# A change to a kernel

A Trainium2 kernel in Tile for eight cores. Each change is traced through the code before it is run; then its result is given, and at the end why.

## The inputs

From the reference program:

~~~python
kernel_name = 'mk_adj_preln_d4_adj_r2_e67ba2'
~~~

The reference program's inputs, by name, type and shape, before any split over the cores:

~~~text
x: bfloat16 [4096, 128]
adj: bfloat16 [4096, 4096]
L0_gnn_W1: bfloat16 [128, 256]
L0_gnn_b1: bfloat16 [256]
L0_gnn_W2: bfloat16 [256, 128]
L0_gnn_b2: bfloat16 [128]
L1_gnn_beta: bfloat16 [1]
L2_gnn_W: bfloat16 [2, 128, 64]
L2_gnn_a_self: bfloat16 [2, 64]
L2_gnn_a_neigh: bfloat16 [2, 64]
L2_gnn_bias: bfloat16 [128]
L3_gnn_W: bfloat16 [4, 128, 128]
L3_gnn_a_src: bfloat16 [4, 128]
L3_gnn_a_tgt: bfloat16 [4, 128]
~~~

## The kernel

This version passes the check below. Parts that the changes do not touch are left out, as marked.

~~~python
from contextlib import ExitStack
from concourse import mybir
import concourse.bass as bass
import concourse.kernels.custom_comms.mesh as mesh
F32 = mybir.dt.float32
BF = mybir.dt.bfloat16
F16 = mybir.dt.float16
A = mybir.AluOpType
AF = mybir.ActivationFunctionType
X = mybir.AxisListType.X
ET = mybir.EngineType
G = [list(range(8))]
STAGE = 4
THETA0 = 4.8828122e-4
NEG = 1e9
def input_shard_spec():
    s8 = ("core_a", "core_b", "hbm")
    return {"adj": (s8, None), "x": (s8, None)}
def kernel(tc, ins, outs):
    nc = tc.nc
    V, S, T, P = nc.vector, nc.scalar, nc.tensor, nc.gpsimd
    def gather(out, in_):
        mesh.tile_mesh_allgather_device(tc, out, in_, "R p f -> S p R f", replica_groups=G)
    class Fill:
        def __init__(self):
            self.q = []
        def __call__(self, n=1):
            for _ in range(min(n, len(self.q))):
                self.q.pop(0)()
    with ExitStack() as stk:
# ... lines 31 to 36 left out
        R0, R1, R2, R3, R4 = [big.tile([128, 16384], BF, name="R%d" % i) for i in range(5)]
        Lall = gp.tile([128, 8, 512], F16, name="Lall", tag="ga")
# ... lines 39 to 45 left out
        def load(eng, r):
            eng.dma_start(out=adjn[:, r], in_=adjd[:, :, r * 512:(r + 1) * 512])
        for r in range(3):
            load(nc.sync, r)
        W1b = R2[:, 0:256]
        W2b = R2[:, 256:512].rearrange("p (k d) -> p k d", k=2)
        b1 = lp.tile([1, 256], BF, name="b1")
        b2 = lp.tile([1, 128], BF, name="b2")
        beta = sb.tile([128, 1], F32, name="beta")
        bias2 = sb.tile([128, 128], F32, name="bias2")
        Wc2 = sb.tile([128, 2, 64], BF, name="Wc2")
        av2 = R2[:, 1024:1280].rearrange("p (k h d) -> p k h d", k=2, h=2)
        W3 = sb.tile([128, 4, 128], BF, name="W3")
        av3 = R2[:, 1280:2304].rearrange("p (k h d) -> p k h d", k=2, h=4)
        idf = sb.tile([128, 128], F32, name="idf")
# ... lines 61 to 63 left out
        P.dma_start(out=b1[:], in_=ins["L0_gnn_b1"].rearrange("(o f) -> o f", o=1))
        P.dma_start(out=b2[:], in_=ins["L0_gnn_b2"].rearrange("(o d) -> o d", o=1))
        P.dma_start(out=beta[:], in_=ins["L1_gnn_beta"][:].partition_broadcast(128))
        P.dma_start(out=bias2[:], in_=ins["L2_gnn_bias"][:].partition_broadcast(128))
        ones1 = sb.tile([128, 128], F32, name="ones1")
        V.memset(ones1[:], 1.0)
        epsln = sb.tile([128, 1], F32, name="epsln")
        V.memset(epsln[:], 1e-5)
        bad = sb.tile([128, 4], F32, name="bad")
        epsn = sb.tile([128, 1], F32, name="epsn")
        V.memset(epsn[:], 1e-7)
        idb = sb.tile([128, 128], BF, name="idb")
        id9 = sb.tile([128, 128], BF, name="id9")
        SEL = sb.tile([128, 512], BF, name="SEL")
        SPL = sb.tile([128, 4, 32], BF, name="SPL")
        RB = sb.tile([128, 2, 4, 32], BF, name="RB")
        wa2 = sb.tile([128, 4], F32, name="wa2")
        wa3 = sb.tile([128, 8], F32, name="wa3")
        junk = sb.tile([128, 128], F32, name="junk")
        junka = sb.tile([128, 128], F32, name="junka")
        Xr = sb.tile([128, 4, 128], F32, name="Xr")
        Q = sb.tile([128, 4, 128], F32, name="Q")
        rs = sb.tile([128, 4], F32, name="rs")
        def weights_dot(out, w, a):
            V.tensor_tensor_reduce(out=junk[:, 0:w.shape[-1]], in0=w, in1=a, scale=1.0, scalar=0.0,
                                   op0=A.mult, op1=A.add, accum_out=out)
        def small(name, shape=(128, 4)):
            return wk.tile(list(shape), F32, name=name)
        def dot4(out, in0, in1, scale):
            for b in range(4):
                V.tensor_tensor_reduce(out=junk[:], in0=in0(b), in1=in1(b), scale=scale, scalar=0.0,
                                       op0=A.mult, op1=A.add, accum_out=out[:, b:b + 1])
        def stats(src, parts=None):
            st, mv, lv = small("st", (128, 4, 6)), small("mv", (128, 4, 2)), small("lv")
            for b in range(4):
                if parts is None:
                    V.bn_stats(out=st[:, b, :], in_=src[:, b, :])
            for b in range(4):
                V.bn_aggr(out=mv[:, b, :], in_=st[:, b, :] if parts is None else parts[:, b])
            S.activation(out=lv[:], in_=mv[:, :, 1], func=AF.Ln, bias=epsln[:])
            S.activation(out=rs[:], in_=lv[:], func=AF.Exp, scale=-0.5)
            for b in range(4):
                V.tensor_scalar(out=Q[:, b, :], in0=src[:, b, :], scalar1=mv[:, b, 0:1], scalar2=0.0,
                                op0=A.subtract, op1=A.max)
        def sumsq_q(lo):
            ss = small("ssq")
            for b in range(2):
                S.activation(out=junka[:, lo:], in_=Q[:, b + 2, lo:], func=AF.Square, accum_out=ss[:, b + 2:b + 3])
            for b in range(2):
                V.tensor_tensor_reduce(out=junk[:, lo:], in0=Q[:, b, lo:], in1=Q[:, b, lo:], scale=1.0, scalar=0.0,
                                       op0=A.mult, op1=A.add, accum_out=ss[:, b:b + 1])
            return ss
        def split3(dst, src, shape):
            r = wk.tile(shape, F32, name="sp%d" % shape[1])
            V.tensor_copy(out=dst[0], in_=src)
            V.tensor_tensor(out=r[:], in0=src, in1=dst[0], op=A.subtract)
            V.tensor_copy(out=dst[1], in_=r[:])
            V.tensor_tensor(out=dst[2], in0=r[:], in1=dst[1], op=A.subtract)
        def tt(out, a, b, op):
            V.tensor_tensor(out=out[:], in0=a[:], in1=b[:], op=op)
        def log_gain(ss, name, between=None):
            lg, g = small(name + "l"), small(name)
            V.tensor_scalar(out=lg[:], in0=ss[:], scalar1=1e-14, scalar2=None, op0=A.max)
            S.activation(out=lg[:], in_=lg[:], func=AF.Ln)
            S.activation(out=g[:], in_=lg[:], func=AF.Exp, scale=-0.5)
            if between:
                between()
            V.tensor_scalar(out=g[:], in0=g[:], scalar1=THETA0, scalar2=1.0, op0=A.mult, op1=A.max)
            return g
        adjT = R1[:].rearrange("p (c i) -> p c i", i=512)
        EA = R2[:].rearrange("p (b r c q) -> p b r c q", b=4, r=8, c=4)
        mt = R4[:, 0:2048].rearrange("p (b j) -> p b j", b=4)
        amax = sb.tile([128, 4], BF, name="amax")
        T0 = sb.tile([128, 4], F32, name="T0")
        ps0 = l0.enter_context(tc.psum_pool(name="ps0", bufs=1))
        yps = [ps0.tile([128, 2, 128], F32, name="yps%d" % k) for k in range(2)]
# ... lines 140 to 142 left out
        def transposes(r):
            for c2 in (2 * r, 2 * r + 1):
                pt = pt0.tile([128, 2, 512], BF, name="pt", tag="pt")
                for k in range(2):
                    bj = (c2 * 2 + k) % 4
                    for b in range(4):
                        T.transpose(pt[:, k, b * 128:(b + 1) * 128],
                                    adjn[:, r, b, bj::4], idb[:])
                (S.copy if c2 % 2 == 0 or r < 2 else V.tensor_copy)(out=adjT[:, c2 * 2:c2 * 2 + 2, :], in_=pt[:])
        def rowmax(r):
            if r == 1:
                V.tensor_tensor(out=mt[:], in0=adjn[:, 0], in1=adjn[:, 1], op=A.max)
            elif r > 1:
                V.tensor_tensor(out=mt[:], in0=mt[:], in1=adjn[:, r], op=A.max)
        V.tensor_copy(out=idb[:], in_=idf[:])
        V.memset(SEL[:], 0.0)
        for t in (SPL, RB):
            P.memset(t[:], 0.0)
        P.memset(SPL[:, :, 6:13], 1.0)
        wp = pt0.tile([128, 512], F32, name="wp", tag="pt")
        for _ in range(5):
            T.matmul(wp[:], lhsT=idb[:], rhs=SEL[:], start=True, stop=True)
        stats(xb)
        ss = sumsq_q(1)
# ... lines 167 to 172 left out
        Lf = lp.tile([128, 4, 128], F32, name="Lf")
        L16 = lp.tile([128, 512], F16, name="L16")
# ... lines 175 to 181 left out
        hold = lp.tile([1, 4], F16, name="hold")
# ... lines 183 to 188 left out
        nc.sync.dma_start(out=W1b, in_=ins["L0_gnn_W1"][:, :])
        nc.sync.dma_start(out=W2b, in_=ins["L0_gnn_W2"].rearrange("(k f) d -> f k d", k=2))
        nc.sync.dma_start(out=Wc2[:], in_=ins["L2_gnn_W"].rearrange("h f d -> f h d"))
        nc.sync.dma_start(out=av2[:, 0], in_=ins["L2_gnn_a_self"].rearrange("h d -> (h d)").partition_broadcast(128))
# ... lines 193 to 196 left out
        def agg(r):
            for bj in range(4):
                c = r * 4 + bj
                for b in range(4):
                    T.matmul(y(b), lhsT=adjT[:, c, b * 128:(b + 1) * 128], rhs=Lall[:, r, bj * 128:(bj + 1) * 128],
                             start=(c == 0 and b % 2 == 0), stop=(c == 31 and b % 2 == 1), skip_group_check=True)
        def exp_adj(k, w=2):
            b, r = divmod(k, 8)
            S.activation(out=EA[:, b, r:r + w].rearrange("p r c q -> p r q c"),
                         in_=adjn[:, r:r + w, b, :].rearrange("p r (q c) -> p r q c", c=4), func=AF.Exp)
        fe = Fill()
        fe.q += [lambda k=k: exp_adj(2 * k) for k in (4, 8, 12, 5, 9, 13, 6, 10, 14, 7, 11, 15)]
        fe.q += [lambda k=k: exp_adj(k, 1) for k in range(8)]
        transposes(0)
        V.tensor_scalar(out=id9[:], in0=idf[:], scalar1=NEG, scalar2=None, op0=A.mult)
# ... lines 212 to 214 left out
        tt(LL, LL, ss0, A.mult)
        V.tensor_copy(out=Xr[:], in_=xb)
        for r in range(1, 3):
            transposes(r)
            rowmax(r)
        wp = pt0.tile([128, 512], F32, name="wp", tag="pt")
        for _ in range(6):
            T.matmul(wp[:], lhsT=idb[:], rhs=SEL[:], start=True, stop=True)
        for g in range(4):
            V.memset(SEL[32 * g:32 * g + 3, :], 1.0)
        for r in range(3, 8):
            for k in ((0, 1), (2,), (3,), (4,), (5,))[r - 3]:
                agg(k)
            transposes(r)
            rowmax(r)
            fe((0, 0, 1, 1, 0)[r - 3])
        agg(6)
        agg(7)
        lt.close()
        arow = sb.tile([128, 512], BF, name="arow")
        ps2 = l0.enter_context(tc.psum_pool(name="ps2", bufs=1))
        DT = adjT
        BT = R3[:].rearrange("p (c i) -> p c i", i=512)
        fv, fa, fm = Fill(), Fill(), Fill()
        order = [0, 2, 4, 6, 8, 10, 12, 14, 1, 3, 5, 7, 9, 11, 13, 15]
        def diff(q):
            sl = slice(q * 2, q * 2 + 2)
            V.tensor_tensor(out=DT[:, sl], in0=adjT[:, sl], in1=arow[:].unsqueeze(1).to_broadcast([128, 2, 512]),
                            op=A.subtract)
            if q in multiplied:
                fa.q.append(lambda: expd(q))
        def expd(q):
            sl = slice(q * 2, q * 2 + 2)
            S.activation(out=BT[:, sl], in_=DT[:, sl], func=AF.Exp, scale=NEG)
        multiplied = [order[n] for n in (1, 3, 5, 6, 8, 9, 11, 12, 14, 15)]
        for n in (1, 3, 5, 6, 8, 9, 0, 2, 4, 11, 7, 10, 12, 13, 14, 15):
            q = order[n]
            fv.q.append(lambda q=q: diff(q))
        def tree(*ws):
            for w in ws:
                V.tensor_tensor(out=mt[:, :, 0:w], in0=mt[:, :, 0:w], in1=mt[:, :, w:2 * w], op=A.max)
        def row_of_max():
            ap_ = ps2.tile([128, 512], F32, name="ap_", tag="ap")
            for b in range(4):
                T.matmul(ap_[:, b * 128:(b + 1) * 128], lhsT=amax[:, b:b + 1].to_broadcast([128, 128]), rhs=idb[:],
                         start=True, stop=True)
            S.copy(out=arow[:], in_=ap_[:])
        wps = ps2.tile([128, 512], F32, name="wps")
        def warm(n, wps=wps):
            for _ in range(n):
                T.matmul(wps[:], lhsT=idb[:], rhs=SEL[:], start=True, stop=True)
        def misc():
            V.tensor_scalar(out=T0[:], in0=amax[:], scalar1=-1.0, scalar2=1.0, op0=A.mult, op1=A.add)
            V.tensor_scalar(out=T0[:], in0=T0[:], scalar1=-1e9, scalar2=None, op0=A.mult)
            for h in range(2):
                V.memset(RB[:, h, :, 3 * h:3 * h + 3], 1.0)
                split3([RB[:, h, :, 9 + k] for k in range(3)], T0[:], [128, 4])
        def dots(k):
            for h in range(2):
                weights_dot(wa2[:, k * 2 + h:k * 2 + h + 1], Wc2[:, h, :], av2[:, k, h, :])
            for h in range(4):
                weights_dot(wa3[:, k * 4 + h:k * 4 + h + 1], W3[:, h, :], av3[:, k, h, :])
        fm.q += [misc] + [lambda k=k: dots(k) for k in range(2)]
        YY, YL = small("YY"), small("YL")
        warm(5)
        for b in range(4):
            S.activation(out=junka[:], in_=y(b), func=AF.Square, accum_out=YY[:, b:b + 1])
        dot4(YL, y, lambda b: Lf[:, b, :], 2.0)
        g2 = log_gain(YY, "g2", lambda: tree(256))
        ss3 = small("ss3")
        tt(ss3, g2, YY, A.mult)
        tt(ss3, ss3, YL, A.add)
        tt(ss3, ss3, g2, A.mult)
        tt(ss3, ss3, LL, A.add)
        V.tensor_scalar(out=ss3[:], in0=ss3[:], scalar1=1e-14, scalar2=None, op0=A.max)
        l3, rn3, n3, ep, em, f3 = [small(k) for k in ("l3", "rn3", "n3", "ep", "em", "f3")]
        S.activation(out=l3[:], in_=ss3[:], func=AF.Ln)
        S.activation(out=n3[:], in_=l3[:], func=AF.Exp, scale=0.5)
        S.activation(out=ep[:], in_=n3[:], func=AF.Exp)
        S.activation(out=em[:], in_=n3[:], func=AF.Exp, scale=-1.0)
        S.activation(out=rn3[:], in_=l3[:], func=AF.Exp, scale=-0.5)
        fe(1)
        Y = lp.tile([128, 4, 128], F32, name="Y")
        for b in range(4):
            V.scalar_tensor_tensor(out=Y[:, b, :], in0=y(b), scalar=g2[:, b:b + 1], in1=Lf[:, b, :],
                                   op0=A.mult, op1=A.add)
        tt(f3, ep, em, A.subtract)
        V.scalar_tensor_tensor(out=f3[:], in0=f3[:], scalar=0.5, in1=rn3[:], op0=A.mult, op1=A.mult)
        tt(ep, ep, em, A.add)
        for b in range(4):
            if b < 2:
                V.tensor_scalar(out=Y[:, b, :], in0=Y[:, b, :], scalar1=f3[:, b:b + 1], scalar2=None, op0=A.mult)
            else:
                S.activation(out=Y[:, b, :], in_=Y[:, b, :], func=AF.Copy, scale=f3[:, b:b + 1])
        V.tensor_scalar(out=Y[:, :, 0], in0=ep[:], scalar1=0.5, scalar2=None, op0=A.mult)
        fT = [lp.tile([128, 512], BF, name="fT%d" % k) for k in range(2)]
        t1 = [lp.tile([128, 2, 512], BF, name="t1%d" % k) for k in range(2)]
        with tc.psum_pool(name="ps1", bufs=1) as ps1:
            warm(12)
            op_ = ps1.tile([128, 512], F32, name="op_")
            w1p = [ps1.tile([128, 512], F32, name="w1p0"), None]
            for b in range(4):
                T.transpose(op_[:, b * 128:(b + 1) * 128], Y[:, b, :], idf[:])
            S.copy(out=fT[0][:], in_=op_[:])
            V.tensor_tensor(out=fT[1][:], in0=op_[:], in1=fT[0][:], op=A.subtract)
            tree(128, 64, 32)
            V.tensor_reduce(out=amax[:], in_=mt[:, :, 0:32], axis=X, op=A.max)
            row_of_max()
            fv(3)
            w1p[1] = ps2.tile([128, 512], F32, name="w1p1", tag="ap")
            tp = [ps1.tile([128, 2, 128], F32, name="tp%d" % k) for k in range(2)]
            for k in range(2):
                T.matmul(w1p[k][:], lhsT=b1[:, k * 128:(k + 1) * 128], rhs=SEL[0:1, :], start=True, stop=False)
            for b in range(4):
                T.matmul(tp[b // 2][:, b % 2, :], lhsT=SEL[0:1, 0:128], rhs=b2[:], start=(b % 2 == 0), stop=False,
                         skip_group_check=True)
            for p in range(2):
                for k in range(2):
                    T.matmul(w1p[k][:], lhsT=W1b[:, k * 128:(k + 1) * 128], rhs=fT[p][:], start=False, stop=(p == 1))
            for k in range(2):
                S.activation(out=t1[0][:, k, :], in_=w1p[k][:], func=AF.Relu)
                V.scalar_tensor_tensor(out=t1[1][:, k, :], in0=w1p[k][:], scalar=0.0, in1=t1[0][:, k, :],
                                       op0=A.max, op1=A.subtract)
            for k in range(2):
                for p in range(2):
                    for b in range(4):
                        T.matmul(tp[b // 2][:, b % 2, :], lhsT=t1[p][:, k, b * 128:(b + 1) * 128], rhs=W2b[:, k, :],
                                 start=False, stop=(k == 1 and p == 1), skip_group_check=True)
            fa(1)
            for k in range(2):
                V.tensor_tensor(out=Xr[:, 2 * k:2 * k + 2], in0=Xr[:, 2 * k:2 * k + 2], in1=tp[k][:], op=A.add)
        def finish(check=None, tail=None):
            ob = [sb.tile([128, 256], BF, name="ob%d" % k) for k in range(2)]
            oall = gp.tile([128, 2, 8, 256], BF, name="oall", tag="ga")
            def collect(tail=None):
                with tc.collective(replica_groups=G, shared_outs=[oall[:, 0], oall[:, 1]], sems=2) as cc:
                    incs = []
                    if tail:
                        tail(ob)
                    for k in range(2):
                        if not tail:
                            V.tensor_copy(out=ob[k][:], in_=Xr[:, 2 * k:2 * k + 2].rearrange("p b d -> p (b d)"))
                        incs.append(cc.remote_dma_broadcast_einops(oall[:, k], ob[k][:], remote_sem=cc.sems[k],
                                                                   repeat="R p f -> S p R f"))
                    for k in range(2):
                        cc.wait_inc(cc.sems[k], incs[k], acquire=[oall[:, k]])
                ov = outs[0].rearrange("(r p k b) d -> p r k (b d)", r=8, k=2, b=2)
                nc.sync.dma_start(out=ov[:, :, 0], in_=oall[:, 0])
                nc.scalar.dma_start(out=ov[:, :, 1], in_=oall[:, 1])
            collect(tail)
            if check:
                check(collect)
        X0 = ctx(tc.tile_pool(name="dram", bufs=1, space=bass.MemoryType.DRAM)).tile([128, 512], F32, name="X0")
        nc.sync.dma_start(out=X0[:], in_=Xr[:].rearrange("p b d -> p (b d)"))
        if STAGE == 1:
            fv(99)
            fm(9)
            fa(99)
            return finish()
        l0.close()
        l1 = ctx(ExitStack())
        lp = l1.enter_context(tc.sbuf_pool(name="l1", bufs=1))
        stats(Xr)
        ssn = sumsq_q(0)
        tt(r2_, rs, rs, A.mult)
# ... lines 380 to 382 left out
        S.activation(out=rnn[:], in_=rnn[:], func=AF.Exp, scale=-0.5)
        h1 = lp.tile([128, 4, 130], BF, name="h1")
        V.memset(h1[:, :, 128:130], 1.0)
        tt(rnn, rnn, rs, A.mult)
        xh = lp.tile([128, 4, 128], BF, name="xh")
        for b in range(2):
            V.tensor_scalar(out=xh[:, b, :], in0=Q[:, b, :], scalar1=rnn[:, b:b + 1], scalar2=None, op0=A.mult)
        for b in range(2, 4):
            S.activation(out=xh[:, b, :], in_=Q[:, b, :], func=AF.Copy, scale=rnn[:, b:b + 1])
        for b in range(4):
            S.activation(out=h1[:, b, 0:128], in_=Q[:, b, :], func=AF.Copy, scale=rs[:, b:b + 1])
        fa(2)
        xT = lp.tile([128, 512], BF, name="xT")
        xTb = lp.tile([128, 512], BF, name="xTb")
        betc = sb.tile([128, 1], F32, name="betc")
        with tc.psum_pool(name="ps3", bufs=1) as ps3:
            xp = ps3.tile([128, 512], BF, name="xp")
            wps = ps3.tile([128, 512], F32, name="wps1")
            warm(14, wps)
            for b in range(4):
                T.transpose(xp[:, b * 128:(b + 1) * 128], xh[:, b, :], idb[:])
            V.tensor_copy(out=xT[:], in_=xp[:])
            V.tensor_scalar(out=betc[:], in0=beta[:], scalar1=-20.0, scalar2=20.0, op0=A.max, op1=A.min)
            V.tensor_scalar(out=xTb[:], in0=xp[:], scalar1=betc[:], scalar2=None, op0=A.mult)
            warm(10, wps)
        xbuf = gp.tile([128, 2, 8, 256], BF, name="xbuf", tag="ga")
        hbuf = gp.tile([128, 2, 8, 260], BF, name="hbuf", tag="ga")
        xTa, h1a = [[t[:, k] for k in range(2)] for t in (xbuf, hbuf)]
        h1f = h1[:].rearrange("p b d -> p (b d)")
        with tc.collective(replica_groups=G, shared_outs=xTa + h1a, sems=4) as cc:
            incs = []
            for k, (o, i) in enumerate(((xTa[0], xT[:, 0:256]), (h1a[0], h1f[:, 0:260]),
                                        (xTa[1], xT[:, 256:512]), (h1a[1], h1f[:, 260:520]))):
                incs.append((cc.sems[k], cc.remote_dma_broadcast_einops(
                    o, i, remote_sem=cc.sems[k], repeat="R p f -> S p R f"), o))
            for sem, inc, o in incs:
                cc.wait_inc(sem, inc, acquire=[o])
        V.tensor_reduce(out=bad[:, 0:1], in_=ssn[:], axis=X, op=A.min)
        V.tensor_scalar(out=bad[:, 0:1], in0=bad[:, 0:1], scalar1=1e-2, scalar2=None, op0=A.is_lt)
        V.tensor_scalar(out=bad[:, 1:2], in0=beta[:], scalar1=beta[:], scalar2=400.0, op0=A.mult, op1=A.is_gt)
        for _ in range(3):
            fv(3)
            fa(1)
        fe(1)
        PT = R4[:].rearrange("p (c i) -> p c i", i=512)
        rec = small("rec")
        with tc.psum_pool(name="pc", bufs=3) as pc, tc.psum_pool(name="po", bufs=1) as po:
            o1 = [po.tile([128, 2, 130], F32, name="o1%d" % k) for k in range(2)]
            def cosine(n):
                c2 = order[n]
                r, e = divmod(c2, 2)
                cp = pc.tile([128, 2, 512], F32, name="cp")
                for k in range(2):
                    T.matmul(cp[:, k, :], lhsT=xTa[e][:, r, k * 128:(k + 1) * 128], rhs=xTb[:], start=True,
                             stop=c2 in multiplied)
                if c2 not in multiplied:
                    for k in range(2):
                        T.matmul(cp[:, k, :], lhsT=id9[:], rhs=DT[:, c2 * 2 + k, :], start=False, stop=True)
                sl = slice(c2 * 2, c2 * 2 + 2)
                S.activation(out=PT[:, sl], in_=cp[:], func=AF.Exp)
                if c2 in multiplied:
                    V.tensor_tensor(out=PT[:, sl], in0=PT[:, sl], in1=BT[:, sl], op=A.mult)
                fv(1)
                if n in (2, 3, 5, 7):
                    fa(1)
                if n in (7, 10, 13):
                    fm(1)
            def mix(n):
                c2 = order[n]
                r, e = divmod(c2, 2)
                for k in range(2):
                    for b in range(4):
                        T.matmul(o1[b // 2][:, b % 2, 0:129], lhsT=PT[:, c2 * 2 + k, b * 128:(b + 1) * 128],
                                 rhs=h1a[e][:, r, k * 130:k * 130 + 129], start=(n == 0 and k == 0 and b % 2 == 0),
                                 stop=(n == 15 and k == 1 and b % 2 == 1), skip_group_check=True)
# ... lines 458 to 465 left out
            for b in range(4):
                V.scalar_tensor_tensor(out=Xr[:, b, :], in0=o1[b // 2][:, b % 2, 0:128], scalar=rec[:, b:b + 1],
                                       in1=Xr[:, b, :], op0=A.mult, op1=A.add)
        if STAGE == 2:
            return finish()
        l1.close()
        l2 = ctx(ExitStack())
        lp = l2.enter_context(tc.sbuf_pool(name="l2", bufs=1))
        stats(Xr)
        HH = lp.tile([128, 4, 2, 66], BF, name="HH")
        LP = R4[:, 8192:9216].rearrange("p (r f) -> p r f", r=8)
        RAB = R4[:, 9216:10240].rearrange("p (h f) -> p h f", h=2)
        RCT = R4[:, 10240:11264].rearrange("p (h f) -> p h f", h=2)
# ... lines 479 to 481 left out
        nf = lp.tile([128, 32, 2], F32, name="nf")
        mu, r2 = [lp.tile([128, 2, 4], F32, name=k) for k in ("mu", "r2")]
        P.memset(RC4[:], 0.0)
        o2 = lp.tile([128, 4, 128], F32, name="o2")
        sn = lp.tile([128, 4, 4], F32, name="sn")
        hT = lp.tile([128, 512], F32, name="hT", tag="u")
        hTb, hb = [lp.tile([128, 512], BF, name=k) for k in ("hTb", "hb")]
        def row_side():
            split3([RB[:, :, :, 6 + k] for k in range(3)], sn[:, :, 0:2].rearrange("p b h -> p h b"), [128, 2, 4])
            V.tensor_copy(out=RB4[:], in_=RB[:].rearrange("p h b k -> p (h b) k").unsqueeze(2).to_broadcast(
                [128, 8, 4, 32]))
            V.tensor_scalar(out=RC4[:, :, :, 6:12], in0=RB4[:, :, :, 6:12], scalar1=-1.0, scalar2=None, op0=A.mult)
        with tc.psum_pool(name="ps4", bufs=1) as ps4:
            hp = [ps4.tile([128, 256], F32, name="hp%d" % k) for k in range(2)]
            wps = ps4.tile([128, 512], F32, name="wps4")
# ... lines 497 to 502 left out
            S.copy(out=hT[:, 256:512], in_=hp[1][:])
            fe(2)
            warm(2, wps)
            snp = ps4.tile([128, 4, 4], F32, name="snp")
# ... lines 507 to 513 left out
            hbp = ps4.tile([128, 512], BF, name="hbp")
# ... lines 515 to 517 left out
            hhp = ps4.tile([128, 4, 2, 64], F32, name="hhp")
            for b in range(4):
                T.matmul(hhp[:, b], lhsT=ones1[0:1, :], rhs=bias2[0:1, :], start=(b == 0), stop=False,
                         skip_group_check=True)
            for b in range(4):
                T.matmul(hhp[:, b], lhsT=hTb[:, b * 128:(b + 1) * 128], rhs=Wc2[:], start=False, stop=(b == 3),
                         skip_group_check=True)
            V.memset(HH[:, :, :, 64:66], 1.0)
# ... lines 526 to 528 left out
        HHa = gp.tile([128, 8, 528], BF, name="HHa", tag="ga")
        HHv = HHa[:].rearrange("p r (c h d) -> p r c h d", c=4, h=2)
        av = SPLa[:].rearrange("p r (c k) -> p (r c) k", c=4)[:, :, 0:6].rearrange("p c (h k) -> p c h k", k=3)
        M = R3[:].rearrange("p (c i) -> p c i", i=512)
        with tc.psum_pool(name="pt4", bufs=1) as pt4, tc.psum_pool(name="pz", bufs=3) as pz, \
# ... lines 534 to 536 left out
            lpp = pt4.tile([128, 8, 128], BF, name="lpp", tag="tp")
# ... lines 538 to 540 left out
            wz = pz.tile([128, 2, 512], F32, name="wz", tag="zp")
            warm(2, wz[:, 0])
            def chunk_max(eng, h, c):
                eng.tensor_scalar(out=M[:, c, :], in0=DT[:, c, :], scalar1=NEG, scalar2=nf[:, c, h:h + 1],
                                  op0=A.mult, op1=A.add)
            def fold(w, a, c):
                V.tensor_tensor(out=M[:, a:a + w], in0=M[:, a:a + w], in1=M[:, c:c + w], op=A.max)
            def chunk_max_pe(c2):
                mz = pz.tile([128, 2, 512], F32, name="mz", tag="zp")
                for k in range(2):
                    g, r = (c2 * 2 + k) % 4, c2 // 2
                    T.matmul(mz[:, k, :], lhsT=LP[32 * g:32 * g + 32, r, :], rhs=SEL[32 * g:32 * g + 32, :],
                             start=True, stop=False, tile_position=(32 * g, 0))
                for k in range(2):
                    T.matmul(mz[:, k, :], lhsT=id9[:], rhs=DT[:, c2 * 2 + k, :], start=False, stop=True)
                S.copy(out=M[:, c2 * 2:c2 * 2 + 2, :], in_=mz[:])
            def max_first():
# ... lines 558 to 571 left out
            def max_second():
                for c in range(16, 32):
                    chunk_max(P, 1, c)
                for c in (9, 10, 11, 0, 1, 2, 3):
                    chunk_max(V, 1, c)
                fold(4, 4, 8)
                for c in range(12, 16):
                    chunk_max(V, 1, c)
                for a, q in ((0, 3), (4, 4), (0, 5), (4, 6), (0, 7), (0, 1)):
                    fold(4, a, 4 * q)
                fold(2, 0, 2)
                fold(1, 0, 1)
            def row_side_t():
                rbp = pt4.tile([128, 2, 512], BF, name="rbp", tag="tp")
                for h in range(2):
                    for b in range(4):
                        T.transpose(rbp[:, h, b * 128:(b + 1) * 128], RB4[:, h * 4 + b].rearrange("p g k -> p (g k)"), idb[:])
                S.copy(out=RAB[:], in_=rbp[:])
            def max_tail_a(h):
                mp = pt4.tile([128, 4, 128], BF, name="mp", tag="tp")
# ... lines 592 to 602 left out
            def max_tail_b(h):
                rcp = pt4.tile([128, 512], BF, name="rcp", tag="tp")
                for b in range(4):
                    T.transpose(rcp[:, b * 128:(b + 1) * 128], RC4[:, h * 4 + b].rearrange("p g k -> p (g k)"), idb[:])
                V.tensor_copy(out=RCT[:, h, :], in_=rcp[:])
            zt = {}
            NDV = 6
            def scores_a(t):
                h, r = divmod(t, 8)
                zs = [pz.tile([128, 2, 512], F32, name="zp", tag="zp") for _ in range(2)]
# ... lines 613 to 616 left out
                def mask(n):
                    for q in range(n):
                        T.matmul(z(q), lhsT=id9[:], rhs=DT[:, r * 4 + q, :], start=(n == 4), stop=(n == 2))
                def side(R, start, stop):
                    for q in range(4):
                        T.matmul(z(q), lhsT=LP[32 * q:32 * q + 32, r, :], rhs=R[32 * q:32 * q + 32, h, :],
                                 start=start, stop=stop and q >= 2, tile_position=(32 * q, 0))
                if t < NDV:
                    mask(4)
                    side(RAB, False, False)
                else:
                    side(RAB, True, False)
                    side(RCT, False, True)
                    mask(2)
            def scores_c(t):
# ... lines 632 to 634 left out
                if t < NDV:
                    for q in range(4):
                        T.matmul(z(q), lhsT=LP[32 * q:32 * q + 32, r, :], rhs=RCT[32 * q:32 * q + 32, h, :],
                                 start=False, stop=True, tile_position=(32 * q, 0))
                else:
                    zm = R3[:, 8192 + t % 2 * 2048:10240 + t % 2 * 2048].bitcast(F32).rearrange("p (c i) -> p c i", c=2)
# ... lines 641 to 645 left out
            def context(t):
                h, r = divmod(t, 8)
                if r == 0:
                    oo[h] = po2.tile([128, 4, 66], F32, name="oo") if h == 0 else \
                        pt4.tile([128, 4, 66], F32, name="oo1", tag="tp")
                for q in range(4):
                    c = r * 4 + q
                    for b in range(4):
                        T.matmul(oo[h][:, b, 0:65], lhsT=PT[:, c % 16, b * 128:(b + 1) * 128], rhs=HHv[:, r, q, h, 0:65],
                                 start=(c == 0 and b == 0), stop=(c == 31 and b == 3), skip_group_check=True)
            oo = {}
            e2 = lp.tile([128, 4, 128], F32, name="e2", tag="u")
            def norm2(h, oo):
                hs = slice(h * 64, h * 64 + 64)
                V.reciprocal(out=r2[:, h, :], in_=oo[:, :, 64])
                V.tensor_tensor(out=o2[:, :, hs], in0=oo[:, :, 0:64],
                                in1=r2[:, h, :].unsqueeze(2).to_broadcast([128, 4, 64]), op=A.mult)
                V.tensor_scalar(out=e2[:, :, hs], in0=o2[:, :, hs], scalar1=0.0, scalar2=None, op0=A.min)
            st3 = lp.tile([128, 4, 2, 6], F32, name="st3")
            fd = Fill()
            def elu2(h):
                hs = slice(h * 64, h * 64 + 64)
                S.activation(out=e2[:, :, hs], in_=e2[:, :, hs], func=AF.Exp)
                V.scalar_tensor_tensor(out=o2[:, :, hs], in0=o2[:, :, hs], scalar=0.0, in1=Xr[:, :, hs],
                                       op0=A.max, op1=A.add)
                fd.q.append(lambda: V.tensor_tensor(out=Xr[:, :, hs], in0=e2[:, :, hs], in1=o2[:, :, hs], op=A.add))
                fd.q += [lambda b=b: V.bn_stats(out=st3[:, b, h, :], in_=Xr[:, b, hs]) for b in range(4)]
            max_first()
            row_side_t()
            scores_a(0)
            fe(5)
            wz = pz.tile([128, 2, 512], F32, name="wz", tag="zp")
            warm(5, wz[:, 0])
# ... lines 679 to 682 left out
            max_second()
            V.tensor_scalar(out=Xr[:], in0=Xr[:], scalar1=-1.0, scalar2=None, op0=A.add)
            scores_c(0)
            for t in range(16):
# ... lines 687 to 693 left out
                if t == 14:
                    wz = pz.tile([128, 2, 512], F32, name="wz", tag="zp")
# ... lines 696 to 705 left out
            elu2(1)
            fe(3)
            fd(9)
            stats(Xr, st3)
        if STAGE == 3:
            return finish()
# ... lines 712 to 716 left out
        FT = [R1[:, 0:8192], R1[:, 8192:16384], R4[:, 0:8192], R4[:, 8192:16384]]
        FT = [f.rearrange("p (c i) -> p c i", i=512) for f in FT]
        h3a = R3[:, 8192:12288].rearrange("p (r f) -> p r f", r=8)
        Gt = [R3[:, 12288 + 2048 * k:14336 + 2048 * k].rearrange("p (c d) -> p c d", d=128) for k in range(2)]
        hT3 = lp.tile([128, 512], F32, name="hT3", tag="acc")
        h3b = lp.tile([128, 512], BF, name="h3b")
        an = lp.tile([128, 4, 8], F32, name="an")
        am = lp.tile([32, 1], F32, name="am")
        agl = lp.tile([128, 18], F32, name="agl")
        agh = lp.tile([128, 8, 18], F32, name="agh")
        Ag = lp.tile([128, 4], F32, name="Ag")
        wA, u2, cn = [lp.tile([128, 4, 4], F32, name=k) for k in ("wA", "u2", "cn")]
        cr4 = lp.tile([4, 128], BF, name="cr4")
        g4 = lp.tile([4, 8, 128], BF, name="g4", tag="ok")
        cnb = lp.tile([128, 4, 4], BF, name="cnb")
        cbb = lp.tile([128, 4, 512], BF, name="cbb", tag="cbb")
        crows = {}
        def crow_gather(h):
            crows[h] = gp.tile([128, 8, 512], BF, name="crow", tag="ga")
            gather(crows[h][:], cbb[:, h, :])
        with tc.psum_pool(name="ps5", bufs=1) as ps5:
            hp = [ps5.tile([128, 256], F32, name="hp%d" % k) for k in range(2)]
            wps = ps5.tile([128, 512], F32, name="wps5")
# ... lines 740 to 747 left out
            warm(1, wps)
            fe(3)
            anp = ps5.tile([128, 4, 8], F32, name="anp")
            for b in range(4):
# ... lines 752 to 754 left out
            atp = ps5.tile([32, 128], F32, name="atp")
# ... lines 756 to 758 left out
            agp = ps5.tile([128, 4, 8], F32, name="agp")
# ... lines 760 to 762 left out
            gather(agh[:], agl[:])
            fe(2)
            V.tensor_reduce(out=Ag[:], in_=agh[:, :, 0:16].rearrange("p r (b h) -> p h r b", h=4), axis=mybir.AxisListType.XY,
                            op=A.max)
# ... lines 767 to 772 left out
            crp = ps5.tile([4, 128], BF, name="crp", tag="bp", bufs=2)
            T.transpose(crp[:], cnb[:, :, 0], idb[:])
            V.tensor_copy(out=cr4[:], in_=crp[:])
            def own_factors(h, bp):
                for b in range(4):
                    T.matmul(bp[:, b * 128:(b + 1) * 128], lhsT=cnb[:, b, h:h + 1].to_broadcast([128, 128]), rhs=idb[:],
                             start=True, stop=True)
                S.copy(out=cbb[:, h, :], in_=bp[:])
            warm(2, wps)
            own_factors(1, ps5.tile([128, 512], F32, name="bp", tag="bp", bufs=2))
            for h in range(2):
                crows[h] = gp.tile([128, 8, 512], BF, name="crow", tag="ga")
# ... lines 785 to 790 left out
        acc = lp.tile([128, 512], F32, name="acc")
        UT = lp.tile([128, 512], BF, name="UT")
        ve0 = lp.tile([128, 512], F32, name="ve0")
        lnq = lp.tile([128, 1], F32, name="lnq")
        V.memset(lnq[:], -1.3862943611198906)
        dl = lp.tile([128, 8, 16], F32, name="dl")
        rd = lp.tile([128, 8, 16], F32, name="rd")
# ... lines 798 to 802 left out
        def weights_max(s, b, lo=0, hi=2048):
            h, j0 = s // 2, (s % 2) * 2048
            cr = crows[h][:].rearrange("p r c -> p (r c)")
            V.tensor_scalar(out=Fn[s % 3][:, b, lo:hi], in0=cr[:, j0 + lo:j0 + hi], scalar1=wA[:, b, h:h + 1],
                            scalar2=u2[:, b, h:h + 1], op0=A.max, op1=A.mult)
        def weights_mul(s, b, lo=0, hi=2048, eng=None):
            f, j0 = Fn[s % 3][:, b, lo:hi], (s % 2) * 2048
            (eng or V).tensor_tensor(out=f, in0=f, in1=EAn[:, b, j0 + lo:j0 + hi], op=A.mult)
        def flip(s, c):
            fp = pf.tile([128, 512], BF, name="fp", tag="fp")
            for b in range(4):
                T.transpose(fp[:, b * 128:(b + 1) * 128], Fn[s % 3][:, b, c * 128:(c + 1) * 128], idb[:])
            return fp
        def unload(s, c, fp, dve):
            out, ac = FT[s % 4][:, c, :], dl[:, s, c:c + 1]
            if dve:
                V.tensor_scalar(out=out, in0=fp[:], scalar1=1.0, scalar2=0.0, op0=A.mult, op1=A.add, accum_out=ac)
            else:
                S.activation(out=out, in_=fp[:], func=AF.Copy, accum_out=ac)
        das = {}
        def den_send(s):
            das[s] = lp.tile([128, 8, 16], F32, name="da", tag="da", bufs=2)
            gather(das[s][:], dl[:, s, :])
        def den_recv(s):
            V.tensor_reduce(out=rd[:, s, :], in_=das[s][:].rearrange("p r c -> p c r"), axis=X, op=A.add)
            V.reciprocal(out=rd[:, s, :], in_=rd[:, s, :])
        def scale_pool(s):
            c0 = (s % 2) * 16
            for k in (0, 8):
                P.tensor_tensor(out=Gt[s % 2][:, k:k + 8], in0=h3v[:, c0 + k:c0 + k + 8, :],
                                in1=rd[:, s, k:k + 8].unsqueeze(2).to_broadcast([128, 8, 128]), op=A.mult)
        def scale_dve(s):
            c0 = (s % 2) * 16
            for c in range(16):
                V.tensor_scalar(out=Gt[s % 2][:, c, :], in0=h3v[:, c0 + c, :], scalar1=rd[:, s, c:c + 1], scalar2=None,
                                op0=A.mult)
        def sum_u(s, c):
            if s % 2 == 0 and c == 0:
                ups[s // 2] = pu.tile([128, 512], F32, name="up", tag="up", bufs=2)
            T.matmul(ups[s // 2][:], lhsT=Gt[s % 2][:, c, :], rhs=FT[s % 4][:, c, :],
                     start=(s % 2 == 0 and c == 0), stop=(s % 2 == 1 and c == 15))
        def vals_a(h):
            S.copy(out=UT[:], in_=ups[h][:])
        def vals_b(h):
            vst[h] = pu.tile([128, 512], F32, name="vp", tag="vp")
            for b in range(4):
                T.matmul(vst[h][:, b * 128:(b + 1) * 128], lhsT=idb[:], rhs=h3b[:, b * 128:(b + 1) * 128],
                         start=(b == 0), stop=False, skip_group_check=True)
            for b in range(4):
                T.matmul(vst[h][:, b * 128:(b + 1) * 128], lhsT=UT[:, b * 128:(b + 1) * 128], rhs=W3[:, h, :],
                         start=False, stop=True, skip_group_check=True)
        def vals_c(h):
            if h == 0:
                V.tensor_scalar(out=acc[:], in0=vst[h][:], scalar1=0.0, scalar2=None, op0=A.max)
            else:
                V.scalar_tensor_tensor(out=acc[:], in0=vst[h][:], scalar=0.0, in1=acc[:], op0=A.max, op1=A.add)
        ves = {}
        def vals_d(h):
            if h == 1:
                ve12 = lp.tile([128, 2, 512], F32, name="ve12", tag="cbb")
                ves[1], ves[2] = ve12[:, 0], ve12[:, 1]
            e = ve0[:] if h == 0 else ves[h]
            ves[h] = e
            S.activation(out=e, in_=vst[h][:], func=AF.Relu, scale=-1.0)
            S.activation(out=e, in_=e, func=AF.Exp, scale=-1.0)
        for r in range(8):
            rp = pu.tile([128, 512], F32, name="rp", tag="up", bufs=2)
# ... lines 870 to 873 left out
            if r == 3:
                fe(99)
        for lo, hi in ((0, 1024), (1024, 2048)):
            for b in (3, 0, 1, 2):
# ... lines 878 to 882 left out
        LAG = 10
        for s in range(8):
# ... lines 885 to 908 left out
            if s == 1:
                for h in (2, 3):
                    own_factors(h, pu.tile([128, 512], F32, name="bp", tag="vp"))
# ... lines 912 to 933 left out
        for c in range(16):
            sum_u(6, c)
        Xf = Xr[:].rearrange("p b d -> p (b d)")
        V.tensor_scalar(out=Xf, in0=Xf, scalar1=4.0, scalar2=-4.0, op0=A.mult, op1=A.add)
        for k in (acc[:], ves[0], ves[1]):
# ... lines 939 to 943 left out
        V.tensor_tensor(out=Xf, in0=Xf, in1=ves[2], op=A.add)
        V.tensor_reduce(out=bad[:, 0:1], in_=agh[:, :, 16:18], axis=mybir.AxisListType.XY, op=A.add)
        ok = lp.tile([128, 8, 16], F32, name="ok", tag="ok")
        V.tensor_scalar(out=ok[:], in0=rd[:], scalar1=1e-20, scalar2=None, op0=A.is_ge)
        V.scalar_tensor_tensor(out=ok[:], in0=rd[:], scalar=1e20, in1=ok[:], op0=A.is_le, op1=A.mult,
                               accum_out=bad[:, 1:2])
        V.scalar_tensor_tensor(out=bad[:, 2:3], in0=bad[:, 1:2], scalar=127.5, in1=bad[:, 0:1], op0=A.is_lt, op1=A.add)
        badp = pu.tile([1, 1], F32, name="badp", tag="up", bufs=2)
        T.matmul(badp[:], lhsT=bad[:, 2:3], rhs=ones1[:, 0:1], start=True, stop=True)
        flag = lp.tile([1, 1], mybir.dt.int32, name="flag")
        V.tensor_copy(out=flag[:], in_=badp[:])
        fl = nc.values_load(flag[0:1, 0:1], min_val=0, max_val=1 << 20)
        def tail(ob):
            vp = [pf.tile([128, 256], F32, name="vp%d" % k, tag="fp") for k in range(2)]
            for b in range(4):
                T.matmul(vp[b // 2][:, b % 2 * 128:b % 2 * 128 + 128], lhsT=idb[:], rhs=h3b[:, b * 128:(b + 1) * 128],
                         start=(b % 2 == 0), stop=False, skip_group_check=True)
            hs = [slice(k * 256, k * 256 + 256) for k in range(2)]
            for k in range(2):
                S.copy(out=UT[:, hs[k]], in_=ups[3][:, hs[k]])
                for b in (2 * k, 2 * k + 1):
                    T.matmul(vp[k][:, b % 2 * 128:b % 2 * 128 + 128], lhsT=UT[:, b * 128:(b + 1) * 128], rhs=W3[:, 3, :],
                             start=False, stop=True, skip_group_check=True)
            for k in range(2):
                S.activation(out=ve0[:, hs[k]], in_=vp[k][:], func=AF.Relu, scale=-1.0)
# ... lines 969 to 973 left out
        def safe_path():
# ... lines 975 to 977 left out
            def alloc(n):
                cur[0] += n
                return f4[:, cur[0] - n:cur[0]]
# ... lines 981 to 992 left out
            for r in range(8):
                load(nc.sync, r)
            nc.sync.dma_start(out=Xr[:].rearrange("p b d -> p (b d)"), in_=X0[:])
            with tc.psum_pool(name="sf", bufs=1) as sf:
                def pa():
                    return sf.tile([128, 512], F32, name="pa", tag="pa", bufs=2)
                for c in range(32):
                    tb = sf.tile([128, 512], BF, name="tb")
# ... lines 1001 to 1003 left out
                def row_of(dst, src):
                    p_ = pa()
                    for b in range(4):
                        V.tensor_copy(out=mb[:, 0:128], in_=src[:, b:b + 1].to_broadcast([128, 128]))
                        T.transpose(p_[:, b * 128:(b + 1) * 128], mb[:, 0:128], idf[:])
                    V.tensor_copy(out=dst, in_=p_[:])
                def norm():
                    stats(Xr)
                    V.tensor_tensor(out=hn, in0=Q[:], in1=rs[:].unsqueeze(2).to_broadcast([128, 4, 128]), op=A.mult)
                    p_ = pa()
                    for b in range(4):
                        T.transpose(p_[:, b * 128:(b + 1) * 128], hn[:, b, :], idf[:])
                    V.tensor_copy(out=hT, in_=p_[:])
                def row_attn(term, rhs, w):
                    def scores(r):
                        term(r, z4[0])
                        V.tensor_scalar(out=z4[1], in0=adjT[:, 4 * r:4 * r + 4], scalar1=-1.0, scalar2=1.0,
                                        op0=A.mult, op1=A.add)
                        V.scalar_tensor_tensor(out=z4[0], in0=z4[1], scalar=-1e9, in1=z4[0], op0=A.mult, op1=A.add)
# ... lines 1023 to 1035 left out
                    oo = [sf.tile([128, 2, 130], F32, name="oo%d" % k) for k in range(2)]
# ... lines 1037 to 1066 left out
                def term1(r, z):
                    for q in range(4):
                        p_ = pa()
                        T.matmul(p_[:], lhsT=hTa[:, r, q * 128:(q + 1) * 128], rhs=hT, start=True, stop=True)
                        V.tensor_scalar(out=mb, in0=srow, scalar1=ncs[:, r, q:q + 1], scalar2=1e-7, op0=A.mult, op1=A.add)
                        V.reciprocal(out=mb, in_=mb)
                        V.scalar_tensor_tensor(out=z[:, q], in0=p_[:], scalar=beta[:], in1=mb, op0=A.mult, op1=A.mult)
                row_attn(term1, lambda r, q: g1v[:, r].rearrange("p (c d) -> p c d", c=4)[:, q, 0:129], 129)
                V.tensor_tensor(out=Xr[:], in0=Xr[:], in1=o, op=A.add)
                norm()
                snv = sn[:, 0:16].rearrange("p (b k) -> p b k", b=4)
# ... lines 1078 to 1092 left out
                for h in range(2):
                    V.tensor_copy(out=nn[:, 0:4], in_=snv[:, :, h])
                    row_of(srow, nn[:, 0:4])
                    def term2(r, z):
                        for q in range(4):
                            V.tensor_scalar(out=z[:, q], in0=srow, scalar1=ncs[:, r, q * 4 + 2 + h:q * 4 + 3 + h],
                                            scalar2=None, op0=A.add)
# ... lines 1100 to 1104 left out
                    S.activation(out=e[:, :, 0:64], in_=e[:, :, 0:64], func=AF.Exp)
                    V.scalar_tensor_tensor(out=o[:, :, 0:64], in0=o[:, :, 0:64], scalar=0.0, in1=Xr[:, :, hs],
                                           op0=A.max, op1=A.add)
                    V.scalar_tensor_tensor(out=Xr[:, :, hs], in0=e[:, :, 0:64], scalar=-1.0, in1=o[:, :, 0:64],
                                           op0=A.add, op1=A.add)
                norm()
# ... lines 1111 to 1122 left out
                mx, cm, ds = [lp.tile([128, 32], F32, name=k, tag="sf" + k) for k in ("mx", "cm", "ds")]
# ... lines 1124 to 1128 left out
                    def scores3(r):
                        for q in range(4):
                            V.tensor_scalar(out=z4[0][:, q], in0=srow, scalar1=ncs[:, r, q * 4 + h:q * 4 + h + 1],
                                            scalar2=None, op0=A.add)
                        V.scalar_tensor_tensor(out=z4[0], in0=z4[0], scalar=0.2, in1=z4[0], op0=A.mult, op1=A.max)
                        V.tensor_tensor(out=z4[0], in0=z4[0], in1=adjT[:, 4 * r:4 * r + 4], op=A.add)
# ... lines 1135 to 1167 left out
        def check(collect):
            l3p.close()
            with tc.If(fl > 0):
                safe_path()
                collect()
        finish(check, tail)
~~~

## The check

Each version is built for the chip and then run in the instruction-level simulator with its race detector on. The run must end, and the outputs must be finite and agree with the reference within bounds. A version can fail by a data race, a semaphore race, a deadlock, NaN or inf, wrong values, a read of memory that it has not written, or a refusal by the build. The simulator fills memory that was never written with NaN and refuses most reads of bytes that still belong to an earlier tile. Tile gives a tile its slot at its first write; tiles of one tag take their slots in the order in which the code first writes them, while other ready work may be reordered; a deadlock over slots is found when the kernel is built.

## Change 1, to the kernel above

~~~diff
--- before.py
+++ after.py
@@ -277,7 +277,7 @@
         fm.q += [misc] + [lambda k=k: dots(k) for k in range(2)]
         YY, YL = small("YY"), small("YL")
         warm(5)
-        for b in range(4):
+        for b in (2, 3, 0, 1):
             S.activation(out=junka[:], in_=y(b), func=AF.Square, accum_out=YY[:, b:b + 1])
         dot4(YL, y, lambda b: Lf[:, b, :], 2.0)
         g2 = log_gain(YY, "g2", lambda: tree(256))
@@ -293,7 +293,6 @@
         S.activation(out=ep[:], in_=n3[:], func=AF.Exp)
         S.activation(out=em[:], in_=n3[:], func=AF.Exp, scale=-1.0)
         S.activation(out=rn3[:], in_=l3[:], func=AF.Exp, scale=-0.5)
-        fe(1)
         Y = lp.tile([128, 4, 128], F32, name="Y")
         for b in range(4):
             V.scalar_tensor_tensor(out=Y[:, b, :], in0=y(b), scalar=g2[:, b:b + 1], in1=Lf[:, b, :],
@@ -306,27 +305,25 @@
                 V.tensor_scalar(out=Y[:, b, :], in0=Y[:, b, :], scalar1=f3[:, b:b + 1], scalar2=None, op0=A.mult)
             else:
                 S.activation(out=Y[:, b, :], in_=Y[:, b, :], func=AF.Copy, scale=f3[:, b:b + 1])
+        fe(1)
         V.tensor_scalar(out=Y[:, :, 0], in0=ep[:], scalar1=0.5, scalar2=None, op0=A.mult)
         fT = [lp.tile([128, 512], BF, name="fT%d" % k) for k in range(2)]
         t1 = [lp.tile([128, 2, 512], BF, name="t1%d" % k) for k in range(2)]
         with tc.psum_pool(name="ps1", bufs=1) as ps1:
             warm(12)
             op_ = ps1.tile([128, 512], F32, name="op_")
-            w1p = [ps1.tile([128, 512], F32, name="w1p0"), None]
+            w1p = [ps1.tile([128, 512], F32, name="w1p%d" % k) for k in range(2)]
             for b in range(4):
                 T.transpose(op_[:, b * 128:(b + 1) * 128], Y[:, b, :], idf[:])
             S.copy(out=fT[0][:], in_=op_[:])
             V.tensor_tensor(out=fT[1][:], in0=op_[:], in1=fT[0][:], op=A.subtract)
             tree(128, 64, 32)
             V.tensor_reduce(out=amax[:], in_=mt[:, :, 0:32], axis=X, op=A.max)
-            row_of_max()
-            fv(3)
-            w1p[1] = ps2.tile([128, 512], F32, name="w1p1", tag="ap")
-            tp = [ps1.tile([128, 2, 128], F32, name="tp%d" % k) for k in range(2)]
+            tp = ps1.tile([128, 4, 128], F32, name="tp")
             for k in range(2):
                 T.matmul(w1p[k][:], lhsT=b1[:, k * 128:(k + 1) * 128], rhs=SEL[0:1, :], start=True, stop=False)
             for b in range(4):
-                T.matmul(tp[b // 2][:, b % 2, :], lhsT=SEL[0:1, 0:128], rhs=b2[:], start=(b % 2 == 0), stop=False,
+                T.matmul(tp[:, b, :], lhsT=SEL[0:1, 0:128], rhs=b2[:], start=(b == 0), stop=False,
                          skip_group_check=True)
             for p in range(2):
                 for k in range(2):
@@ -335,14 +332,14 @@
                 S.activation(out=t1[0][:, k, :], in_=w1p[k][:], func=AF.Relu)
                 V.scalar_tensor_tensor(out=t1[1][:, k, :], in0=w1p[k][:], scalar=0.0, in1=t1[0][:, k, :],
                                        op0=A.max, op1=A.subtract)
+            row_of_max()
             for k in range(2):
                 for p in range(2):
                     for b in range(4):
-                        T.matmul(tp[b // 2][:, b % 2, :], lhsT=t1[p][:, k, b * 128:(b + 1) * 128], rhs=W2b[:, k, :],
+                        T.matmul(tp[:, b, :], lhsT=t1[p][:, k, b * 128:(b + 1) * 128], rhs=W2b[:, k, :],
                                  start=False, stop=(k == 1 and p == 1), skip_group_check=True)
-            fa(1)
             for k in range(2):
-                V.tensor_tensor(out=Xr[:, 2 * k:2 * k + 2], in0=Xr[:, 2 * k:2 * k + 2], in1=tp[k][:], op=A.add)
+                V.tensor_tensor(out=Xr[:, 2 * k:2 * k + 2], in0=Xr[:, 2 * k:2 * k + 2], in1=tp[:, 2 * k:2 * k + 2], op=A.add)
         def finish(check=None, tail=None):
             ob = [sb.tile([128, 256], BF, name="ob%d" % k) for k in range(2)]
             oall = gp.tile([128, 2, 8, 256], BF, name="oall", tag="ga")
@@ -420,7 +417,7 @@
         V.tensor_reduce(out=bad[:, 0:1], in_=ssn[:], axis=X, op=A.min)
         V.tensor_scalar(out=bad[:, 0:1], in0=bad[:, 0:1], scalar1=1e-2, scalar2=None, op0=A.is_lt)
         V.tensor_scalar(out=bad[:, 1:2], in0=beta[:], scalar1=beta[:], scalar2=400.0, op0=A.mult, op1=A.is_gt)
-        for _ in range(3):
+        for _ in range(4):
             fv(3)
             fa(1)
         fe(1)
~~~

### Trace

1. The hunks, in order.
 - The Square loop over y(b) runs in the order 2, 3, 0, 1; it touches YY columns and junka.
 - fe(1) moves from before Y to after the scaling of Y; it touches EA in R2.
 - w1p[1] moves from ps2 tag "ap" to ps1; tp becomes one [128, 4, 128] tile in ps1 instead of two.
 - row_of_max() moves after the t1 loop; fv(3) in layer 0 is removed.
 - The b2 matmuls and the W2b matmuls index tp[:, b, :], with start only at b == 0.
 - fa(1) after the W2b matmuls is removed; the Xr add reads tp[:, 2k:2k+2].
 - After the layer 1 collective, the loop of fv(3) and fa(1) runs four times instead of three.

2. The Square order. Each b writes its own column YY[:, b:b+1], and junka is only a discard target on one engine. log_gain reads all four columns after the loop whatever their order. This closes with `accum_out=YY[:, b:b + 1]`.

3. The moved fe(1). The list starts with k=4, so exp_adj(8): divmod(8, 8) gives b=1, r=0, and EA[:, 1, 0:2] is elements 4096 to 5119 of R2. W1b and W2b lie at 0:512, av2 at 1024:1280, av3 at 1280:2304. Earlier the loop over r made fe(0, 0, 1, 1, 0), so the moved call pops the third entry, k=12, exp_adj(24): b=3, r=0, elements from 12288. No overlap with the weights, and the number of pops stays the same.

4. PSUM space in ps1. The old tiles were op_, w1p0, tp0, tp1: four banks. The new ones are op_, w1p0, w1p1, tp: four banks, since tp holds 4 * 128 * 4 = 2048 bytes, exactly one bank. ps2 keeps "ap" and wps. No growth.

5. Accumulation in tp. Can a start flag destroy another group? At b=0, start=True clears the bits over the bank and overwrites columns 0:128. At b=1, 2, 3, start=False finds clear bits and overwrites columns 128:512. The Trainium skill's PSUM page gives this idiom: the first flag only on the first matmul in the bank, and later groups on disjoint columns overwrite. All 16 W2b matmuls then add. All use 128 output partitions, so no quadrant is left out. Each column range gets k=0, 1 and p=0, 1.

6. The read of tp by V. The halves tp[:, 0:2] and tp[:, 2:4] have [128, 2, 128] shape, like Xr's slice, and only one input is PSUM. Tile tracks the dependency on the last matmuls of the same tile. Legal.

7. row_of_max after the t1 loop. It reads amax, written by `V.tensor_reduce(out=amax[:]...`, already traced before it; it writes ap_ and then arow by S.copy. The "ap" tag now has only this tile, so no slot wait on w1p[1]. The readers of arow are diff calls. arow is in sb, which survives l0.close(). With fv(3) gone, the first diff is after the collective, so arow has its writer first.

8. The Fill queues, since fv and fa calls were both removed and added. fv holds 16 diffs in the order n = 1, 3, 5, 6, 8, 9, 0, 2, 4, 11, 7, 10, 12, 13, 14, 15. An fa entry exists only once diff has run: `fa.q.append(lambda: expd(q))`. Fill pops only what is there: `for _ in range(min(n, len(self.q)))`.
 Old count: layer 0 fv(3) queued 1, 3, 5; fa(1) ran 1; fa(2) ran 3, 5; three rounds ran 6, 8, 9; cosine at n in (2, 3, 5, 7) ran 11, 12, 14, 15. That is 1 + 2 + 3 + 4 = 10, equal to len(multiplied). So no hidden fa call is needed for the balance.

9. New count. The stage 1 drain with fa(99) is under `if STAGE == 1`, and STAGE is 4. At `fa(2)` in layer 1, no printed fv call has run, so fa.q is empty and nothing is popped; lines 380-382 lie between but show no name here. The four rounds:
 - round 1: diffs 1, 3, 5; fa runs expd for n=1.
 - round 2: diffs 6, 8, 9; fa runs 3.
 - round 3: diffs 0, 2, 4; fa runs 5.
 - round 4: diffs 11, 7, 10; fa runs 6.
 Left in fa: 8, 9, 11. The diff total is 12, as before, and cosine's fv(1) adds 12, 13, 14, 15 at n = 0 to 3. All DT slices are thus in time.

10. fa inside cosine: n=2 runs 8, n=3 runs 9, n=5 runs 11, n=7 runs 12. That is 4 + 4 = 8 of ten. The entries for n=14 and n=15 stay in the queue. Does some later trip pop them before use? `if n in (2, 3, 5, 7): fa(1)` has no further trip. Lines 458-465 are left out; the old count needed nothing there.

11. Consumers by trip. n=1 reads BT of order[1]=2, written in round 1. n=8 reads order[8]=1, written at n=2. n=12 reads order[12]=9, written at n=7. n=14: c2 = order[14] = 13 is in multiplied, so `V.tensor_tensor(out=PT[:, sl], in0=PT[:, sl], in1=BT[:, sl], op=A.mult)` reads BT[:, 26:28], elements 13312 to 14335 of R3. n=15: c2=15 reads BT[:, 30:32], elements 15360 to 16383. Neither expd ran.

12. Could R3 hold something else there? adjn is read by exp_adj up to fe(99) in layer 3, while M and Gt overwrite R3 earlier, so adjn is not in R3. adjT is R1, EA and the early weights are R2, mt and PT are R4. The only printed writer of R3 before cosine is expd. M's writes come in layer 2. So these bytes have no printed writer; lines left out near the start could have used R3, but even stale contents would not be the exponentiated mask for these chunks.

13. Weighing. The order and PSUM changes close. The certain fault on every schedule is that two of ten expd calls are never issued, and cosine(14) is expected to read never-written SBUF in R3, which the simulator holds as NaN. The same event would otherwise show as NaN. The forecast is a read of unwritten memory, with NaN as the nearby alternative.

Verdict before the run: it reads memory that it has not written, or goes out of bounds (chance of passing: 4 in 100).

### Result

The version read memory that it had not written, or went out of bounds.

~~~text
concourse.bass_interp.WorkerFailure: Worker process crashed during simulation: 1 (exit code 1), 2 (exit code 1), 3 (exit code 1), 4 (exit code 1), 5 (exit code 1), 6 (exit code 1), 7 (exit code 1), 8 (exit code 1)
Worker 1 raised RuntimeError: Attempt to read data for sbuf tensor R3_114 (id: 9) accessed memory that's uninitialized
(The other workers' errors are in this exception's `raised`, and on stderr.)
~~~

## Trying a fix

Steps 10 and 11 found this fault: R3_114 in the message is R3, which `BT` views, and the two unpopped `expd` entries leave its slices for n=14 and n=15 unwritten. A repair can supply two more pops before those trips; `cosine` has them due latest.

~~~diff
--- before.py
+++ after.py
@@ -441,5 +441,5 @@
                     V.tensor_tensor(out=PT[:, sl], in0=PT[:, sl], in1=BT[:, sl], op=A.mult)
                 fv(1)
-                if n in (2, 3, 5, 7):
+                if n in (2, 3, 5, 7, 9, 11):
                     fa(1)
                 if n in (7, 10, 13):
~~~

The four rounds pop 1, 3, 5, 6; the six trips pop 8, 9, 11, 12, 14, 15, ten in all. Each is traced before the trip that reads it: 14 at trip 9 and 15 at trip 11, their diffs at trips 2 and 3. No tile or bank is added. A second fault hidden by the crash, or left-out calls of `cosine` in another order, remains a small risk. Chance of passing: 92 in 100.

The patched version passed the check.

The pass confirms that ten pops issued ahead of their consumers remove the unwritten read, and it bears out the recount; the patched version was not run on a chip. The patch cures the fault and gives up no part of the change. It leaves `fa(2)` in layer 1 meeting an empty queue. Another place to mend is the loop of four rounds, where two of the `fa(1)` calls could pop two entries each. The order of the `cosine` calls rests on left-out lines.

## Why change 1 failed

An entry of `fa.q` exists only once its `diff` has run, and a pop takes at most `min(n, len(self.q))`, so a call on an empty queue is lost and is not made up later. The rule comes from the code of `Fill`. Before the change, `fv(3)` in layer 0 filled the queue ahead of `fa(1)` and `fa(2)`. The change removes that `fa(1)`, leaves `fa(2)` with nothing to pop and adds one round, so eight entries are popped where ten were. On a chip the multiply would take arbitrary SBUF contents as the mask factor for the chunks of the two missing entries, so the result would be harmed (not run).

The trace in hindsight. Steps 8 to 11 decided it and hold: the empty `fa(2)` and the count of pops against consumers. One detail of step 12 does not hold: no printed line writes `Gt` before `fe(99)`, and the calls of its writers, `scale_pool` and `scale_dve`, are not printed. `M`, which spans R3 and is written in layer 2, is enough for that step's conclusion about `adjn`. Step 12 rested partly on left-out lines for whether R3 was written earlier; the message settles that some bytes of R3 that were read had never been written. It does not name the instruction that read them; that the multiply in `cosine` is the read is likely, and the pass of the patched version, which changes only the pops, supports it.

To carry over. When a change moves or removes calls that fill or drain a queue whose pop is silently capped by its length, replay the queue at every call and check that each entry is issued before its consumer; a matching number of requested pops is not enough.
